# A change to a kernel

A Trainium2 kernel in raw Bass. Each change is traced through the code before it is run; then its result is given, and at the end why.

## The inputs

The reference program's inputs, by name, type and shape:

~~~text
x: float32 [6250, 96]
src: int32 [200000]
dst: int32 [200000]
edge_attr_32: float32 [200000, 32]
L0_gnn_W1: float32 [96, 96]
L0_gnn_b1: float32 [96]
L0_gnn_W2: float32 [96, 96]
L0_gnn_b2: float32 [96]
L0_gnn_ln_in_w: float32 [96]
L0_gnn_ln_in_b: float32 [96]
L0_gnn_ln_out_w: float32 [96]
L0_gnn_ln_out_b: float32 [96]
L1_gnn_W1: float32 [96, 96]
L1_gnn_b1: float32 [96]
L1_gnn_W2: float32 [96, 96]
L1_gnn_b2: float32 [96]
L1_gnn_gamma: float32 [96]
L1_gnn_beta: float32 [96]
L1_gnn_eps: float32 [1]
L2_gnn_W0: float32 [96, 96]
L2_gnn_b0: float32 [96]
L2_gnn_g0: float32 [96]
L2_gnn_be0: float32 [96]
L2_gnn_W1: float32 [96, 96]
L2_gnn_b1: float32 [96]
L2_gnn_g1: float32 [96]
L2_gnn_be1: float32 [96]
L3_gnn_W1_msg: float32 [96, 96]
L3_gnn_W1_edge: float32 [32, 96]
L3_gnn_W1_root: float32 [96, 96]
L3_gnn_b1: float32 [96]
L3_gnn_W2_msg: float32 [96, 96]
L3_gnn_W2_edge: float32 [32, 96]
L3_gnn_W2_root: float32 [96, 96]
L3_gnn_b2: float32 [96]
~~~

## The kernel

This version passes the check below. Parts that the changes do not touch are left out, as marked.

~~~python
from contextlib import ExitStack
import concourse.bass as bass
from concourse import mybir
P = 128
N = 6250
E = 200000
D = 96
DE = 32
NT = (N + P - 1) // P
GT = 4
NG = (NT + GT - 1) // GT
TT = NG * GT
TAIL = N - (NT - 1) * P
QUAD = 4 * P
CH = 16
HALF = CH * P
BODIES = (E + 2 * HALF - 1) // (2 * HALF)
HALVES = 2 * BODIES
EP = HALVES * HALF
SLOTS = 8
# ... lines 21 to 31 stand in the diff
        "L1_gnn_b1", "L1_gnn_b2", "L1_gnn_gamma", "L1_gnn_beta", "L2_gnn_b0", "L2_gnn_g0", "L2_gnn_be0",
        "L2_gnn_b1", "L2_gnn_g1", "L2_gnn_be1", "L3_gnn_b1", "L3_gnn_b2"]
# ... lines 34 to 36 left out
KINDS = [SUM, SUM, SUM, SUM, SUM, MAX, MAX]
def gnn_program(nc, a, out):
    with ExitStack() as ctx:
        def sb(name, shape, dt=F32):
            return ctx.enter_context(nc.sbuf_tensor(name, shape, dt))
        def ps(name, shape, dt=F32):
            return ctx.enter_context(nc.psum_tensor(name, shape, dt))
        def sem(name):
            return ctx.enter_context(nc.semaphore(name))
        table_d = nc.dram_tensor("table_scratch", (NT * P, D), F32, kind="Internal").ap()
# ... lines 47 to 52 stand in the diff
        V = sb("V", [P, TT, D])
        Z = sb("Z", [P, TT, D])
        rows = sb("rows", [P, len(ROWS), D])
        mats = sb("mats", [D, len(MATS), D])
        emats = sb("emats", [DE, 2, D])
        gin_eps = sb("gin_eps", [P, 1])
        iota_i = sb("iota_i", [P, P], I32)
        part_i = sb("part_i", [P, 1], I32)
        iota_f = sb("iota_f", [P, P])
        iota_b = sb("iota_b", [P, P], BF16)
        part_f = sb("part_f", [P, 1])
        ident = sb("ident", [P, P])
        upper = sb("upper", [P, P])
        ones = sb("ones", [P, P])
        real_row = sb("real_row", [P, 1])
        zero_b = sb("zero_b", [P, P], BF16)
        count = sb("count", [P, TT])
        upto = sb("upto", [P, TT])
        colsum = sb("colsum", [P, TT])
        has_edge = sb("has_edge", [P, TT])
        dinv = sb("dinv", [P, TT])
        last_row = sb("last_row", [P, TT], U32)
        last_a = sb("last_a", [P, TT], I32)
        last_b = sb("last_b", [P, TT], I32)
        mean = sb("mean", [P, TT])
        rstd = sb("rstd", [P, TT])
# ... lines 79 to 104 stand in the diff
        psM = ps("psM", [P, QUAD])
        psX = ps("psX", [P, QUAD])
# ... lines 107 to 110 left out
        s_iota = sem("iota_made")
# ... lines 112 to 118 left out
        s_cnt = sem("count_copied")
        s_pre = sem("prefix_done")
        s_v = sem("vector_chain")
        s_to_act = sem("vector_to_scalar")
# ... lines 123 to 141 stand in the diff
        s_yt = sem("linear_transpose_copied")
        s_lm = sem("linear_product_done")
        s_lo = sem("linear_product_copied")
        s_outr = sem("output_ready")
        s_out = sem("output_stored")
        def node(t):
            return t[:, 0:NT, :]
        def per_node(t):
            return t[:, 0:NT].unsqueeze(2).to_broadcast([P, NT, D])
        def per_feature(t):
            return t.unsqueeze(1).to_broadcast([P, NT, D])
# ... lines 153 to 156 left out
        LIN = [(U, "L0_gnn_W1", V), (U, "L0_gnn_W2", V), (U, "L1_gnn_W1", V), (U, "L1_gnn_W2", V),
               (H, "L2_gnn_W0", V), (H, "L2_gnn_W1", V), (H, "L3_gnn_W1_msg", V), (H, "L3_gnn_W1_root", V),
               (H, "L3_gnn_W2_msg", V), (H, "L3_gnn_W2_root", V)]
# ... lines 160 to 170 stand in the diff
                         ).then_inc(s_prev, 16)
            sp.dma_start(X[:, 0:NT - 1, :], a["x"][0:(NT - 1) * P, :].rearrange("(t p) d -> p t d", p=P)
                         ).then_inc(s_x, 16)
            sp.dma_start(X[0:TAIL, NT - 1, :], a["x"][(NT - 1) * P:N, :]).then_inc(s_x, 16)
            for i, name in enumerate(ROWS):
                sp.dma_start(rows[:, i, :], a[name].partition_broadcast(P)).then_inc(s_param, 16)
            for i, name in enumerate(MATS):
                sp.dma_start(mats[:, i, :], a[name]).then_inc(s_param, 16)
            for i, name in enumerate(EDGE_MATS):
                sp.dma_start(emats[:, i, :], a[name]).then_inc(s_param, 16)
            sp.dma_start(gin_eps[:, :], a["L1_gnn_eps"].partition_broadcast(P)).then_inc(s_param, 16)
# ... lines 182 to 207 stand in the diff
                         ).then_inc(s_out, 16)
            sp.dma_start(out[(NT - 1) * P:N, :], X[0:TAIL, NT - 1, :]).then_inc(s_out, 16)
            sp.wait_ge(s_out, 32)
        @block.gpsimd
# ... lines 212 to 239 stand in the diff
            pe.wait_ge(s_const, 1)
            hist = psX[:, 0:64]
            nc.tensor.matmul(hist, zero_b[:, :], zero_b[:, 0:64], start=True, stop=False)
            with pe.Fori(0, BODIES) as it:
                for h in range(2):
                    pe.wait_ge(s_hot, it * 2 + (h + 1))
                    for c in range(CH):
                        last = nc.tensor.matmul(hist, hot_lo[:, h, c, :], hot_hi[:, h, c, :], start=False, stop=False)
                    last.then_inc(s_hotu, 1)
            nc.tensor.matmul(hist, zero_b[:, :], zero_b[:, 0:64], start=False, stop=True).then_inc(s_hist, 1)
# ... lines 250 to 255 stand in the diff
                    pe.wait_ge(s_stage, g + (NG * j + 1))
                    pe.wait_ge(s_yt, g + (NG * j + 1))
                    for t in range(GT):
                        last = nc.tensor.transpose(psT[0:D, t * P:(t + 1) * P], stage[:, t, :], ident[:, :])
                    last.then_inc(s_lt, 1)
                    pe.wait_ge(s_yt, g + (NG * j + 2))
                    pe.wait_ge(s_lo, g + (NG * j + 1))
                    for t in range(GT):
                        last = nc.tensor.matmul(psM[:, t * D:(t + 1) * D], yT[:, t * P:(t + 1) * P], mat(w),
# ... lines 265 to 278 stand in the diff
                        if KINDS[k] == MAX:
                            last = nc.tensor.matmul(psF[b][0:D, c * P:(c + 1) * P], rows_in, ident[:, :],
# ... lines 281 to 295 stand in the diff
                        if s + 1 < SLOTS:
# ... lines 297 to 307 stand in the diff
                        nc.tensor.matmul(psX[:, i * D:(i + 1) * D], ones[:, :], bn_a[:, :], start=True, stop=True
# ... lines 309 to 318 stand in the diff
                act.wait_ge(s_to_act, handed[0])
                call().then_inc(s_from_act, 1)
            def square_and_root():
                from_vector(lambda: nc.scalar.activation(node(Z), node(Z), ACT.Square))
                from_vector(lambda: nc.scalar.activation(rstd[:, 0:NT], rstd[:, 0:NT], ACT.Sqrt))
            def linear(j):
                src, w, dst = LIN[j]
                act.wait_ge(s_lin, j + 1)
                with act.Fori(0, NG) as g:
                    act.wait_ge(s_lt, g + (NG * j + 1))
                    nc.scalar.copy(stage[:, :, :], src[:, bass.ds(g * GT, GT), :]).then_inc(s_stage, 1)
# ... lines 330 to 372 stand in the diff
            linear(6)
            conv(5)
            linear(7)
            linear(8)
            conv(6)
            linear(9)
        @block.vector
        def _(dve):
            chained, handed, to_pe = [0], [0], [0]
            V_ = nc.vector
            def link(ins):
                chained[0] += 1
                ins.then_inc(s_v, 1)
                dve.wait_ge(s_v, chained[0])
            def scalar_turn():
                handed[0] += 1
                dve.sem_inc(s_to_act, 1)
# ... lines 390 to 401 stand in the diff
            V_.tensor_scalar(ident[:, :], iota_f[:, :], part_f[:, 0:1], None, ALU.is_equal)
            V_.tensor_scalar(upper[:, :], iota_f[:, :], part_f[:, 0:1], None, ALU.is_ge)
            V_.tensor_scalar(real_row[:, :], part_f[:, :], float(TAIL), None, ALU.is_lt)
            V_.memset(hot_hi, 0.0).then_inc(s_const, 1)
# ... lines 406 to 411 stand in the diff
            link(V_.tensor_scalar(lo_i, dst_i, 7, None, ALU.logical_shift_right))
            link(V_.tensor_copy(hi_f, lo_i))
            with dve.Fori(0, BODIES) as it:
                for h in range(2):
                    dve.wait_ge(s_hotu, it * 2 + (h + 1))
                    for c in range(CH):
                        e = it * (2 * CH) + (h * CH + c)
                        V_.tensor_scalar(hot_lo[:, h, c, :], iota_b[:, :], lo_f[:, bass.ds(e, 1)], None, ALU.is_equal)
                        last = V_.tensor_scalar(hot_hi[:, h, c, 0:TT], iota_b[:, 0:TT], hi_f[:, bass.ds(e, 1)], None,
                                                ALU.is_equal)
                    last.then_inc(s_hot, 1)
            dve.wait_ge(s_hist, 1)
            V_.tensor_copy(count[:, :], psX[:, 0:TT]).then_inc(s_cnt, 1)
            dve.wait_ge(s_cnt, 1)
            V_.tensor_scalar(has_edge[:, :], count[:, :], 0.0, None, ALU.is_gt)
            link(V_.tensor_scalar(dinv[:, :], count[:, :], 1.0, None, ALU.add))
            scalar_turn()
# ... lines 429 to 437 stand in the diff
            link(V_.tensor_scalar(last_b[:, :], last_a[:, :], P - 1, 4, ALU.bitwise_and, ALU.logical_shift_left))
            V_.tensor_scalar(last_u, last_a[:, :], 7, CH - 1, ALU.logical_shift_right, ALU.bitwise_and)
            link(V_.tensor_scalar(last_a[:, :], last_a[:, :], 11, 11, ALU.logical_shift_right, ALU.logical_shift_left))
# ... lines 441 to 449 stand in the diff
                link(V_.tensor_reduce(mean[:, 0:NT], node(src), AX.X, ALU.add))
                link(V_.tensor_scalar(mean[:, 0:NT], mean[:, 0:NT], 1.0 / D, None, ALU.mult))
                link(V_.tensor_tensor(node(dst), node(src), per_node(mean), ALU.subtract))
                link(V_.tensor_copy(node(Z), node(dst)))
                scalar_turn()
                link(V_.tensor_reduce(rstd[:, 0:NT], node(Z), AX.X, ALU.add))
                link(V_.tensor_scalar(rstd[:, 0:NT], rstd[:, 0:NT], 1.0 / D, EPS, ALU.mult, ALU.add))
# ... lines 457 to 459 left out
                if w is not None:
                    link(V_.tensor_tensor(node(dst), node(dst), per_feature(row(w)), ALU.mult))
                    link(V_.tensor_tensor(node(dst), node(dst), per_feature(row(b)), ALU.add))
                if relu:
                    link(V_.tensor_scalar(node(dst), node(dst), 0.0, None, ALU.max))
            def linear(j):
                dve.sem_inc(s_lin, 1)
                with dve.Fori(0, NG) as g:
                    dve.wait_ge(s_lt, g + (NG * j + 2))
# ... lines 469 to 490 stand in the diff
                link(V_.tensor_tensor(node(dst), node(x), node(y), ALU.add))
            def add_row(t, name):
                link(V_.tensor_tensor(node(t), node(t), per_feature(row(name)), ALU.add))
# ... lines 494 to 500 stand in the diff
            layernorm(H, X, relu=True)
            layernorm(U, H, "L0_gnn_ln_in_w", "L0_gnn_ln_in_b")
            gcn(0, 0, "L0_gnn_b1")
            link(V_.tensor_scalar(node(U), node(U), 0.0, None, ALU.max))
            gcn(1, 1, "L0_gnn_b2")
# ... lines 506 to 512 stand in the diff
            link(V_.tensor_tensor(node(U), node(V), per_feature(row("L1_gnn_b1")), ALU.add))
            link(V_.tensor_scalar(node(U), node(U), 0.0, None, ALU.max))
            linear(3)
            add_row(V, "L1_gnn_b2")
            def clear_tail(t):
                link(V_.tensor_scalar(t[:, NT - 1, :], t[:, NT - 1, :], real_row[:, 0:1], None, ALU.mult))
            def feature_sums(t, i):
                link(V_.tensor_reduce(bn_a[:, :], node(t).rearrange("p t d -> p d t"), AX.X, ALU.add))
                dve.sem_inc(s_to_pe, 1)
# ... lines 522 to 554 left out
            V_.tensor_tensor(node(X), node(X), node(H), ALU.add).then_inc(s_outr, 1)
def kernel(**inputs):
# ... lines 557 to 559 left out
    src = np.pad(np.asarray(inputs["src"]), (0, EP - E))
    dst = np.pad(np.asarray(inputs["dst"]), (0, EP - E), constant_values=N)
    ea = np.pad(np.asarray(inputs["edge_attr_32"]), ((0, EP - E), (0, 0)))
# ... lines 563 to 568 stand in the diff
    aps = {}
    for name, v in arrays.items():
        dt = U32 if name == "src_chunks" else mybir.dt.from_np(v.dtype)
        aps[name] = nc.dram_tensor(f"in_{name}", v.shape, dt, kind="ExternalInput").ap()
    out = nc.dram_tensor("out_x", (N, D), F32, kind="ExternalOutput").ap()
    gnn_program(nc, aps, out)
    r = run_bass_kernel_spmd(nc, [{f"in_{k}": v for k, v in arrays.items()}], core_ids=[0])
    return r.results[0]["out_x"]
~~~

## The check

Each version is built for the chip and then run in the instruction-level simulator with its race detector on. The run must end, and the outputs must be finite and agree with the reference within bounds. A version can fail by a data race, a semaphore race, a deadlock, NaN or inf, wrong values, a read of memory that it has not written, or a refusal by the build. The simulator fills memory that was never written with NaN and refuses most reads of bytes that still belong to an earlier tile.

## Change 1, to the kernel above

~~~diff
--- before.py
+++ after.py
@@ -21,11 +21,21 @@
 EPS = 1e-5
 NEG = -3.38e38
 SUM, MAX = 0, 1
+W = 16
+WPT = P // W
+READ = 5
+KEYW = 1024
+ABLK = NT * P
+SPLIT = (NT + 1) // 2
+RING = 4
+PARTS = 3
+assert NT * W <= KEYW and NT % RING == 1
 ALU = mybir.AluOpType
 ACT = mybir.ActivationFunctionType
 AX = mybir.AxisListType
 F32 = mybir.dt.float32
 BF16 = mybir.dt.bfloat16
+F16 = mybir.dt.float16
 I32 = mybir.dt.int32
 U32 = mybir.dt.uint32
 ROWS = ["L0_gnn_ln_in_w", "L0_gnn_ln_in_b", "L0_gnn_b1", "L0_gnn_b2", "L0_gnn_ln_out_w", "L0_gnn_ln_out_b",
@@ -47,6 +57,8 @@
         scan_d = nc.dram_tensor("scan_scratch", (EP, D), F32, kind="Internal").ap()
         flag_d = [nc.dram_tensor(f"flag_scratch_{n}", (HALVES, HALF), BF16, kind="Internal").ap()
                   for n in ("sum", "max")]
+        keys_d = nc.dram_tensor("edge_keys_scratch", (EP, 2), F32, kind="Internal").ap()
+        adj_d = nc.dram_tensor("adjacency_scratch", (NT * P, ABLK), BF16, kind="Internal").ap()
         X = sb("X", [P, TT, D])
         H = sb("H", [P, TT, D])
         U = sb("U", [P, TT, D])
@@ -79,26 +91,67 @@
         bn_a = sb("bn_a", [P, D])
         bn_b = sb("bn_b", [P, D])
         bn_c = sb("bn_c", [P, D])
-        idx = sb("idx", [P, 2, CH], U32)
-        keep = sb("keep", [D, 2, HALF], BF16)
-        ea = sb("ea", [DE, 2, HALF])
-        ring = sb("ring", [P, SLOTS * 4, D])
-        scan = sb("scan", [D, 2, QUAD])
-        stored = sb("stored", [P, 2, CH, D])
+        window_of = sb("window_of", [P, P])
+        part_w = sb("part_w", [P, 1])
+        same_window = sb("same_window", [P, P])
+        before_i = sb("before_i", [P, TT], I32)
+        first_edge = sb("first_edge", [1, WPT * TT], I32)
+        real_count = sb("real_count", [P, TT])
+        excess = sb("excess", [P, 4])
+        excess_row = sb("excess_row", [1, P])
+        regular_f = sb("regular_f", [1, 1])
+        regular_i = sb("regular_i", [1, 1], I32)
         stage = sb("stage", [P, GT, D])
         yT = sb("yT", [D, GT * P])
+        region = sb("region", [P, (RING * ABLK + NT * PARTS * D) // 2])
+        used = [0]
+        def carve(parts, shape, dt=F32):
+            size = 1
+            for n in shape:
+                size *= n
+            words = size // (2 if dt == BF16 else 1)
+            piece = region[0:parts, used[0]:used[0] + words]
+            used[0] += words
+            if dt != F32:
+                piece = piece.bitcast(dt)
+            names = "abcd"[:len(shape)]
+            return piece.rearrange(f"p ({' '.join(names)}) -> p {' '.join(names)}",
+                                   **{n: v for n, v in zip(names[1:], shape[1:])})
+        adj = carve(P, [RING, NT, P], BF16)
+        parts = carve(P, [NT, PARTS, D], BF16)
+        used[0] = 0
+        idx = carve(P, [2, CH], U32)
+        keep = carve(D, [2, HALF], BF16)
+        ea = carve(DE, [2, HALF])
+        ring = carve(P, [SLOTS * 4, D])
+        scan = carve(D, [2, QUAD])
+        stored = carve(P, [2, CH, D])
+        used[0] = 0
+        hot_lo = carve(P, [2, CH, P], BF16)
+        hot_hi = carve(P, [2, CH, 64], BF16)
+        same = carve(HALVES, [HALF], BF16)
+        newseg = carve(HALVES, [HALF], BF16)
+        src_i = carve(HALVES, [HALF], I32)
+        key_i = carve(HALVES, [HALF], I32)
+        key_t = carve(HALVES, [HALF], I32)
+        set_up_end = used[0]
+        place_h = carve(P, [NT * W], BF16).bitcast(F16)
+        window_key = carve(P, [NT * WPT])
+        place_i = carve(P, [NT * W], I32)
+        window_key_i = carve(P, [NT * WPT], I32)
+        used[0] = 0
+        built = carve(P, [2, NT, P], BF16)
+        hot_src = carve(P, [2, READ, P], BF16)
+        hot_key = carve(P, [2, READ, NT * W], BF16)
+        keys = carve(P, [WPT, READ, 2])
+        assert used[0] <= set_up_end
         dst_i = H[:, :, :].rearrange("p t d -> p (t d)").bitcast(I32)[:, 0:HALVES * CH]
         lo_i = H[:, :, :].rearrange("p t d -> p (t d)").bitcast(I32)[:, HALVES * CH:2 * HALVES * CH]
         lo_f = U[:, :, :].rearrange("p t d -> p (t d)")[:, 0:HALVES * CH]
         hi_f = U[:, :, :].rearrange("p t d -> p (t d)")[:, HALVES * CH:2 * HALVES * CH]
         cur_i = V[:, :, :].rearrange("p t d -> p (t d)").bitcast(I32)[0:HALVES, 0:HALF]
         prev_i = V[:, :, :].rearrange("p t d -> p (t d)").bitcast(I32)[0:HALVES, HALF:2 * HALF]
-        same = Z[:, :, :].rearrange("p t d -> p (t d)")[0:HALVES, 0:HALF].bitcast(BF16)[:, 0:HALF]
-        newseg = Z[:, :, :].rearrange("p t d -> p (t d)")[0:HALVES, HALF:2 * HALF].bitcast(BF16)[:, 0:HALF]
-        hot_lo = ring[:, :, :].rearrange("p c d -> p (c d)").bitcast(BF16)[:, 0:2 * CH * P].rearrange(
-            "p (h c m) -> p h c m", h=2, c=CH)
-        hot_hi = stored[:, :, :, :].rearrange("p h c d -> p h (c d)").bitcast(BF16)[:, :, 0:CH * 64].rearrange(
-            "p h (c m) -> p h c m", m=64)
+        edge_keys = Z[:, :, :].rearrange("p t d -> p (t d)")[0:HALVES, 0:2 * HALF].rearrange("p (e k) -> p e k", k=2)
         psF = [ps(f"psF{i}", [P, QUAD]) for i in range(2)]
         psB = [ps(f"psB{i}", [P, QUAD]) for i in range(2)]
         psT = ps("psT", [P, QUAD])
@@ -123,19 +176,39 @@
         s_from_act = sem("scalar_to_vector")
         s_to_pe = sem("vector_to_tensor")
         s_from_pe = sem("tensor_to_vector")
-        s_tbl = sem("table_ready")
-        s_tblw = sem("table_written")
-        s_idx = [sem(f"idx_landed_{h}") for h in range(2)]
-        s_keep = [sem(f"keep_landed_{h}") for h in range(2)]
-        s_ea = [sem(f"edge_attr_landed_{h}") for h in range(2)]
-        s_g = [sem(f"gathered_{s}") for s in range(SLOTS)]
-        s_turn = sem("gather_turns")
-        s_fwd = sem("feature_major_done")
-        s_scan = sem("scan_done")
-        s_back = sem("edge_major_done")
-        s_evac = sem("edge_major_copied")
-        s_st = [sem(f"scan_stored_{h}") for h in range(2)]
-        s_agg = sem("aggregates_landed")
+        s_src = sem("src_loaded")
+        s_keys = sem("edge_keys_made")
+        s_keysw = sem("edge_keys_written")
+        s_before = sem("edges_before_made")
+        s_first = sem("first_edges_moved")
+        s_mode = sem("mode_decided")
+        s_kl = [sem(f"keys_landed_{j}") for j in range(WPT)]
+        s_hotw = sem("window_one_hots_made")
+        s_win = sem("window_counts_done")
+        s_wev = sem("window_counts_copied")
+        s_ast = [sem(f"adjacency_stored_{h}") for h in range(2)]
+        s_at = [sem(f"adjacency_landed_{r}") for r in range(RING)]
+        s_parts = sem("parts_ready")
+        s_dag = sem("product_done")
+        s_dev = sem("product_summed")
+        s_turn = sem("turns")
+        class EdgeSems:
+            def __init__(self, kind):
+                self.tbl = sem(f"{kind}_table_ready")
+                self.tblw = sem(f"{kind}_table_written")
+                self.idx = [sem(f"{kind}_idx_landed_{h}") for h in range(2)]
+                self.keep = [sem(f"{kind}_keep_landed_{h}") for h in range(2)]
+                self.ea = [sem(f"{kind}_edge_attr_landed_{h}") for h in range(2)]
+                self.g = [sem(f"{kind}_gathered_{s}") for s in range(SLOTS)]
+                self.fwd = sem(f"{kind}_feature_major_done")
+                self.scan = sem(f"{kind}_scan_done")
+                self.back = sem(f"{kind}_edge_major_done")
+                self.evac = sem(f"{kind}_edge_major_copied")
+                self.st = [sem(f"{kind}_scan_stored_{h}") for h in range(2)]
+                self.agg = sem(f"{kind}_aggregates_landed")
+        edge_sems = [EdgeSems("sum"), EdgeSems("max")]
+        def conv_sems(k):
+            return edge_sems[KINDS[k]], k - (5 if KINDS[k] == MAX else 0)
         s_lin = sem("linear_input_ready")
         s_stage = sem("linear_staged")
         s_lt = sem("linear_transposed")
@@ -160,11 +233,19 @@
         STEPS = [("lin", 0), ("conv", 0), ("lin", 1), ("conv", 1), ("conv", 2), ("lin", 2), ("lin", 3),
                  ("lin", 4), ("conv", 3), ("lin", 5), ("conv", 4),
                  ("lin", 6), ("conv", 5), ("lin", 7), ("lin", 8), ("conv", 6), ("lin", 9)]
+        def adj_tile(d):
+            return adj_d.rearrange("(d p) m -> d p m", p=P)[bass.ds(d, 1), :, :].rearrange("a p m -> p (a m)")
+        def tile_pairs(eng, step):
+            with eng.Fori(0, NT // 2) as i:
+                for buf in range(2):
+                    step(i * 2 + buf, buf, i)
+            step(NT - 1, 0, NT // 2)
         block = ctx.enter_context(nc.Block())
         @block.sync
         def _(sp):
             sp.dma_start(dst_i, a["dst_chunks"].rearrange("h p c -> p h c")).then_inc(s_dst, 16)
             sp.dma_start(cur_i, a["dst_line"].rearrange("(h e) -> h e", e=HALF)).then_inc(s_prev, 16)
+            sp.dma_start(src_i, a["src_line"].rearrange("(h e) -> h e", e=HALF)).then_inc(s_src, 16)
             sp.wait_ge(s_v, 2)
             sp.dma_start(prev_i[0:1, 1:HALF], a["dst_line"][0:HALF - 1].unsqueeze(0)).then_inc(s_prev, 16)
             sp.dma_start(prev_i[1:HALVES, :], a["dst_line"][HALF - 1:EP - 1].rearrange("(h e) -> h e", e=HALF)
@@ -182,26 +263,70 @@
             sp.wait_ge(s_flag, 1)
             sp.dma_start(flag_d[SUM], same).then_inc(s_flagw, 16)
             sp.dma_start(flag_d[MAX], newseg).then_inc(s_flagw, 16)
+            sp.wait_ge(s_keys, 1)
+            sp.dma_start(keys_d.rearrange("(h e) k -> h (e k)", e=HALF), edge_keys.rearrange("p e k -> p (e k)")
+                         ).then_inc(s_keysw, 16)
+            sp.wait_ge(s_before, 1)
+            for j in range(WPT):
+                sp.dma_start(first_edge[0:1, j * TT:(j + 1) * TT], before_i[W * j:W * j + 1, :]).then_inc(s_first, 16)
             sp.wait_ge(s_flagw, 32)
+            sp.wait_ge(s_keysw, 16)
+            sp.wait_ge(s_first, 16 * WPT)
+            sp.wait_ge(s_mode, 1)
+            mode = sp.value_load(regular_i[0:1, 0:1], min_val=0, max_val=1)
+            def build_loads():
+                def load_windows(d, buf, turn):
+                    for j in range(WPT):
+                        sp.wait_ge(s_hotw, d * WPT + (j + 1))
+                        sp.sem_inc(s_turn, 1)
+                        first = sp.value_load(first_edge[0:1, bass.ds(d + j * TT, 1)], min_val=0,
+                                              max_val=EP - READ * P)
+                        sp.dma_start(keys[:, j, :, :].rearrange("p c k -> p (c k)"),
+                                     keys_d[bass.ds(first, READ * P), :].rearrange("(p c) k -> p (c k)", c=READ)
+                                     ).then_inc(s_kl[j], 16)
+                tile_pairs(sp, load_windows)
+                sp.wait_ge(s_ast[0], 16 * (NT // 2 + 2))
+                sp.wait_ge(s_ast[1], 16 * (NT // 2 + 1))
+            def product_loads(k):
+                sp.wait_ge(s_dag, NT * k + RING)
+                with sp.Fori(0, NT // RING) as i:
+                    for r in range(RING):
+                        d = sp.snap(i * RING + r)
+                        sp.wait_ge(s_dag, i * RING + (NT * k + r + 1))
+                        sp.sem_inc(s_turn, 1)
+                        sp.dma_start(adj[:, r, :, :].rearrange("p t c -> p (t c)"), adj_tile(d)
+                                     ).then_inc(s_at[r], 16)
+                sp.wait_ge(s_dag, NT * k + NT)
+                sp.dma_start(adj[:, 0, :, :].rearrange("p t c -> p (t c)"), adj_tile(NT - 1)
+                             ).then_inc(s_at[0], 16)
             def conv_loads(k):
                 kind = KINDS[k]
-                sp.wait_ge(s_tbl, k + 1)
+                s_, n = conv_sems(k)
+                base = 8 * BODIES * n
+                sp.wait_ge(s_.tbl, n + 1)
                 sp.dma_start(table_d.rearrange("(t p) d -> p t d", p=P), node(H if k == 2 else V)
-                             ).then_inc(s_tblw, 16)
+                             ).then_inc(s_.tblw, 16)
                 with sp.Fori(0, BODIES) as it:
                     for h in range(2):
                         half = sp.snap(it * 2 + h)
-                        sp.wait_ge(s_fwd, it * 8 + (8 * BODIES * k + 4 * h + 4))
-                        sp.wait_ge(s_scan, it * 8 + (8 * BODIES * k + 4 * h + 4))
+                        sp.wait_ge(s_.fwd, it * 8 + (base + 4 * h + 4))
+                        sp.wait_ge(s_.scan, it * 8 + (base + 4 * h + 4))
                         sp.sem_inc(s_turn, 1)
                         sp.dma_start(idx[:, h, :], a["src_chunks"][bass.ds(half, 1), :, :].rearrange("a p c -> p (a c)")
-                                     ).then_inc(s_idx[h], 16)
+                                     ).then_inc(s_.idx[h], 16)
                         sp.dma_start(keep[:, h, :], flag_d[kind][bass.ds(half, 1), :].rearrange("a e -> (a e)")
-                                     .partition_broadcast(D)).then_inc(s_keep[h], 16)
+                                     .partition_broadcast(D)).then_inc(s_.keep[h], 16)
                         if kind == MAX:
                             sp.dma_start(ea[:, h, :], a["edge_attr_halves"][bass.ds(half, 1), :, :].rearrange(
-                                "a f e -> f (a e)")).then_inc(s_ea[h], 16)
-            for k in range(len(KINDS)):
+                                "a f e -> f (a e)")).then_inc(s_.ea[h], 16)
+            with sp.If(mode == 1):
+                build_loads()
+                for k in range(5):
+                    product_loads(k)
+            with sp.Else():
+                for k in range(5):
+                    conv_loads(k)
+            for k in (5, 6):
                 conv_loads(k)
             sp.wait_ge(s_outr, 1)
             sp.dma_start(out[0:(NT - 1) * P, :].rearrange("(t p) d -> p t d", p=P), X[:, 0:NT - 1, :]
@@ -212,28 +337,41 @@
         def _(pool):
             nc.gpsimd.iota(iota_i[:, :], pattern=[[1, P]], base=0, channel_multiplier=0).then_inc(s_iota, 1)
             nc.gpsimd.iota(part_i[:, :], pattern=[[0, 1]], base=0, channel_multiplier=1).then_inc(s_iota, 1)
-            for k in range(len(KINDS)):
-                pool.wait_ge(s_tblw, 16 * (k + 1))
+            nc.gpsimd.iota(place_i, pattern=[[1, NT * W]], base=0, channel_multiplier=0).then_inc(s_iota, 1)
+            nc.gpsimd.iota(window_key_i, pattern=[[KEYW, NT * WPT]], base=0, channel_multiplier=0).then_inc(s_iota, 1)
+            pool.wait_ge(s_mode, 1)
+            mode = pool.value_load(regular_i[0:1, 0:1], min_val=0, max_val=1)
+            def gathers(k):
+                s_, n = conv_sems(k)
+                pool.wait_ge(s_.tblw, 16 * (n + 1))
                 with pool.Fori(0, BODIES) as it:
                     for h in range(2):
-                        pool.wait_ge(s_idx[h], it * 16 + (16 * BODIES * k + 16))
-                        pool.wait_ge(s_fwd, it * 8 + (8 * BODIES * k + 4 * h + 4))
+                        pool.wait_ge(s_.idx[h], it * 16 + (16 * BODIES * n + 16))
+                        pool.wait_ge(s_.fwd, it * 8 + (8 * BODIES * n + 4 * h + 4))
                         pool.sem_inc(s_turn, 1)
                         for c in range(CH):
                             nc.gpsimd.indirect_dma_start(
                                 ring[:, h * CH + c, :], None, table_d,
                                 bass.IndirectOffsetOnAxis(ap=idx[:, h, c:c + 1], axis=0)
-                            ).then_inc(s_g[4 * h + c // 4], 16)
-                pool.wait_ge(s_st[0], 16 * (BODIES * (k + 1) + 1))
-                pool.wait_ge(s_st[1], 16 * (BODIES * (k + 1) + 1))
+                            ).then_inc(s_.g[4 * h + c // 4], 16)
+                pool.wait_ge(s_.st[0], 16 * (BODIES * (n + 1) + 1))
+                pool.wait_ge(s_.st[1], 16 * (BODIES * (n + 1) + 1))
                 for t in range(NT):
                     nc.gpsimd.indirect_dma_start(
                         Z[:, t, :], None, scan_d, bass.IndirectOffsetOnAxis(ap=last_row[:, t:t + 1], axis=0)
-                    ).then_inc(s_agg, 16)
+                    ).then_inc(s_.agg, 16)
+            with pool.If(mode == 0):
+                for k in range(5):
+                    gathers(k)
+            for k in (5, 6):
+                gathers(k)
         @block.tensor
         def _(pe):
-            pe.sem_inc(s_fwd, 8)
-            pe.sem_inc(s_back, 2)
+            for s_ in edge_sems:
+                pe.sem_inc(s_.fwd, 8)
+                pe.sem_inc(s_.back, 2)
+            pe.sem_inc(s_win, 2)
+            pe.sem_inc(s_dag, RING)
             pe.sem_inc(s_hotu, 2)
             pe.sem_inc(s_lt, 1)
             pe.sem_inc(s_lm, 1)
@@ -250,6 +388,43 @@
             pe.wait_ge(s_cnt, 1)
             nc.tensor.matmul(psT[:, 0:TT], upper[:, :], count[:, :], start=True, stop=True)
             nc.tensor.matmul(psM[:, 0:TT], ones[:, :], count[:, :], start=True, stop=True).then_inc(s_pre, 1)
+            pe.wait_ge(s_cnt, 2)
+            nc.tensor.matmul(psX[:, 64:64 + TT], same_window[:, :], real_count[:, :], start=True, stop=True
+                             ).then_inc(s_pre, 1)
+            pe.wait_ge(s_cnt, 3)
+            nc.tensor.transpose(psX[0:1, 256:256 + P], excess[:, 2:3], ident[:, :]).then_inc(s_pre, 1)
+            pe.wait_ge(s_mode, 1)
+            mode = pe.value_load(regular_i[0:1, 0:1], min_val=0, max_val=1)
+            def build():
+                pe.wait_ge(s_keysw, 16)
+                def count_windows(d, buf, turn):
+                    for j in range(WPT):
+                        b = j % 2
+                        pe.wait_ge(s_hotw, d * WPT + (j + WPT + 1))
+                        pe.wait_ge(s_wev, d * WPT + (j + 1))
+                        for c in range(READ):
+                            nc.tensor.matmul(psF[b][:, 0:SPLIT * W], hot_src[:, b, c, :], hot_key[:, b, c, 0:SPLIT * W],
+                                             start=(c == 0), stop=(c == READ - 1))
+                            last = nc.tensor.matmul(psB[b][:, 0:(NT - SPLIT) * W], hot_src[:, b, c, :],
+                                                    hot_key[:, b, c, SPLIT * W:NT * W],
+                                                    start=(c == 0), stop=(c == READ - 1))
+                        last.then_inc(s_win, 1)
+                tile_pairs(pe, count_windows)
+            def product(k):
+                pe.wait_ge(s_parts, k + 1)
+                def tile(i, r, landed):
+                    pe.wait_ge(s_at[r], landed)
+                    pe.wait_ge(s_dev, i * RING + (NT * k + r + 1))
+                    for t in range(NT):
+                        last = nc.tensor.matmul(psF[r % 2][:, 0:PARTS * D], adj[:, r, t, :],
+                                                parts[:, t, :, :].rearrange("p s d -> p (s d)"),
+                                                start=(t == 0), stop=(t == NT - 1))
+                    last.then_inc(s_dag, 1)
+                full = NT // RING
+                with pe.Fori(0, full) as i:
+                    for r in range(RING):
+                        tile(i, r, i * 16 + 16 * ((full + (r == 0)) * k + 1))
+                tile(full, 0, 16 * (full + 1) * (k + 1))
             def linear(j):
                 src, w, dst = LIN[j]
                 with pe.Fori(0, NG) as g:
@@ -265,14 +440,15 @@
                                                 start=True, stop=True)
                     last.then_inc(s_lm, 1)
             def conv(k):
-                base = 8 * BODIES * k
+                s_, n = conv_sems(k)
+                base = 8 * BODIES * n
                 def feature_major(it, s):
                     h, q, b = s // 4, s % 4, s % 2
-                    pe.wait_ge(s_scan, it * 8 + (base + s + 7))
-                    pe.wait_ge(s_g[s], it * 64 + (64 * BODIES * k + 64))
+                    pe.wait_ge(s_.scan, it * 8 + (base + s + 7))
+                    pe.wait_ge(s_.g[s], it * 64 + (64 * BODIES * n + 64))
                     if KINDS[k] == MAX:
-                        pe.wait_ge(s_ea[h], it * 16 + (16 * BODIES * (k - 5) + 16))
-                        nc.tensor.matmul(psF[b][0:D, :], emats[:, k - 5, :], ea[:, h, q * QUAD:(q + 1) * QUAD],
+                        pe.wait_ge(s_.ea[h], it * 16 + (16 * BODIES * n + 16))
+                        nc.tensor.matmul(psF[b][0:D, :], emats[:, n, :], ea[:, h, q * QUAD:(q + 1) * QUAD],
                                          start=True, stop=False)
                     for c in range(4):
                         rows_in = ring[:, 4 * s + c, :]
@@ -281,15 +457,15 @@
                                                     start=False, stop=(c == 3))
                         else:
                             last = nc.tensor.transpose(psF[b][0:D, c * P:(c + 1) * P], rows_in, ident[:, :])
-                    last.then_inc(s_fwd, 1)
+                    last.then_inc(s_.fwd, 1)
                 def edge_major(it, s):
                     b = s % 2
-                    pe.wait_ge(s_scan, it * 8 + (base + s + 9))
-                    pe.wait_ge(s_evac, it * 8 + (base + s + 1))
+                    pe.wait_ge(s_.scan, it * 8 + (base + s + 9))
+                    pe.wait_ge(s_.evac, it * 8 + (base + s + 1))
                     for c in range(4):
                         last = nc.tensor.transpose(psB[b][:, c * D:(c + 1) * D], scan[:, b, c * P:(c + 1) * P],
                                                    ident[0:D, 0:D])
-                    last.then_inc(s_back, 1)
+                    last.then_inc(s_.back, 1)
                 with pe.Fori(0, BODIES) as it:
                     feature_major(it, 0)
                     for s in range(SLOTS):
@@ -297,11 +473,18 @@
                             feature_major(it, s + 1)
                         edge_major(it, s)
             pe.wait_ge(s_param, 16 * (len(ROWS) + len(MATS) + len(EDGE_MATS) + 1))
+            with pe.If(mode == 1):
+                build()
             for what, n in STEPS:
                 if what == "lin":
                     linear(n)
+                elif KINDS[n] == MAX:
+                    conv(n)
                 else:
-                    conv(n)
+                    with pe.If(mode == 1):
+                        product(n)
+                    with pe.Else():
+                        conv(n)
                 if (what, n) == ("lin", 3):
                     for i in range(2):
                         pe.wait_ge(s_to_pe, i + 1)
@@ -309,10 +492,14 @@
                                          ).then_inc(s_from_pe, 1)
         @block.scalar
         def _(act):
-            act.sem_inc(s_evac, 2)
+            for s_ in edge_sems:
+                act.sem_inc(s_.evac, 2)
+                act.sem_inc(s_.st[0], 16)
+                act.sem_inc(s_.st[1], 16)
             act.sem_inc(s_lo, 1)
-            act.sem_inc(s_st[0], 16)
-            act.sem_inc(s_st[1], 16)
+            act.sem_inc(s_wev, 2)
+            act.sem_inc(s_ast[0], 16)
+            act.sem_inc(s_ast[1], 16)
             handed = [0]
             def from_vector(call):
                 handed[0] += 1
@@ -330,43 +517,66 @@
                     act.wait_ge(s_lm, g + (NG * j + 2))
                     nc.scalar.copy(dst[:, bass.ds(g * GT, GT), :],
                                    psM[:, 0:GT * D].rearrange("p (t d) -> p t d", d=D)).then_inc(s_lo, 1)
+            def build():
+                def collect(d, buf, turn):
+                    act.wait_ge(s_ast[buf], turn * 16 + 16)
+                    for j in range(WPT):
+                        b, at = j % 2, j * W
+                        act.wait_ge(s_win, d * WPT + (j + 3))
+                        nc.scalar.copy(built[:, buf, 0:SPLIT, at:at + W],
+                                       psF[b][:, 0:SPLIT * W].rearrange("p (t w) -> p t w", w=W))
+                        nc.scalar.copy(built[:, buf, SPLIT:NT, at:at + W],
+                                       psB[b][:, 0:(NT - SPLIT) * W].rearrange("p (t w) -> p t w", w=W)
+                                       ).then_inc(s_wev, 1)
+                    act.wait_ge(s_wev, d * WPT + (WPT + 2))
+                    act.dma_start(adj_tile(d), built[:, buf, :, :].rearrange("p t c -> p (t c)")
+                                  ).then_inc(s_ast[buf], 16)
+                tile_pairs(act, collect)
             def conv(k):
-                base = 8 * BODIES * k
+                s_, n = conv_sems(k)
+                base = 8 * BODIES * n
                 with act.Fori(0, BODIES) as it:
                     for s in range(SLOTS):
                         h, q, b = s // 4, s % 4, s % 2
                         if q == 0:
-                            act.wait_ge(s_st[h], it * 16 + (16 * BODIES * k + 16))
-                        act.wait_ge(s_back, it * 8 + (base + s + 3))
+                            act.wait_ge(s_.st[h], it * 16 + (16 * BODIES * n + 16))
+                        act.wait_ge(s_.back, it * 8 + (base + s + 3))
                         nc.scalar.copy(stored[:, h, q * 4:(q + 1) * 4, :],
-                                       psB[b][:, 0:4 * D].rearrange("p (c d) -> p c d", d=D)).then_inc(s_evac, 1)
+                                       psB[b][:, 0:4 * D].rearrange("p (c d) -> p c d", d=D)).then_inc(s_.evac, 1)
                         if q == 3:
-                            act.wait_ge(s_evac, it * 8 + (base + s + 3))
+                            act.wait_ge(s_.evac, it * 8 + (base + s + 3))
                             act.dma_start(
                                 scan_d.rearrange("(i p c) d -> i p (c d)", p=P, c=CH)[bass.ds(it * 2 + h, 1), :, :]
                                 .rearrange("a p m -> p (a m)"),
-                                stored[:, h, :, :].rearrange("p c d -> p (c d)")).then_inc(s_st[h], 16)
+                                stored[:, h, :, :].rearrange("p c d -> p (c d)")).then_inc(s_.st[h], 16)
             from_vector(lambda: nc.scalar.activation(dinv[:, 0:NT], dinv[:, 0:NT], ACT.Sqrt))
+            act.wait_ge(s_mode, 1)
+            mode = act.value_load(regular_i[0:1, 0:1], min_val=0, max_val=1)
+            with act.If(mode == 1):
+                build()
+            def sums(k):
+                with act.If(mode == 0):
+                    conv(k)
             square_and_root()
             square_and_root()
             linear(0)
-            conv(0)
+            sums(0)
             linear(1)
-            conv(1)
+            sums(1)
             square_and_root()
             square_and_root()
-            conv(2)
+            sums(2)
             linear(2)
             linear(3)
             from_vector(lambda: nc.scalar.activation(node(Z), node(Z), ACT.Square))
             from_vector(lambda: nc.scalar.activation(bn_b[:, :], bn_b[:, :], ACT.Sqrt))
             square_and_root()
             linear(4)
-            conv(3)
+            sums(3)
             from_vector(lambda: nc.scalar.activation(node(U), node(U), ACT.Tanh))
             square_and_root()
             linear(5)
-            conv(4)
+            sums(4)
             from_vector(lambda: nc.scalar.activation(node(U), node(U), ACT.Tanh))
             square_and_root()
             square_and_root()
@@ -390,12 +600,16 @@
                 dve.wait_ge(s_from_act, handed[0])
             link(V_.memset(prev_i[0:1, 0:1], -1))
             link(V_.memset(X[:, :, :], 0.0))
-            dve.sem_inc(s_scan, 8)
+            for s_ in edge_sems:
+                dve.sem_inc(s_.scan, 8)
+            dve.sem_inc(s_hotw, WPT)
+            dve.sem_inc(s_dev, 2)
             dve.sem_inc(s_yt, 1)
-            V_.memset(scan[:, :, :], 0.0)
             V_.memset(zero_b[:, :], 0.0)
             V_.memset(ones[:, :], 1.0)
-            dve.wait_ge(s_iota, 2)
+            dve.wait_ge(s_iota, 4)
+            V_.tensor_copy(place_h, place_i)
+            V_.tensor_copy(window_key, window_key_i)
             V_.tensor_copy(iota_f[:, :], iota_i[:, :])
             V_.tensor_copy(iota_b[:, :], iota_i[:, :])
             link(V_.tensor_copy(part_f[:, :], part_i[:, :]))
@@ -406,6 +620,18 @@
             dve.wait_ge(s_prev, 48)
             link(V_.tensor_tensor(same, cur_i, prev_i, ALU.is_equal))
             V_.tensor_scalar(newseg, same, -NEG, NEG, ALU.mult, ALU.add).then_inc(s_flag, 1)
+            dve.wait_ge(s_src, 16)
+            window_bits, key_bits, place_bits = W.bit_length() - 1, KEYW.bit_length() - 1, 7
+            link(V_.tensor_scalar(key_i, cur_i, window_bits, key_bits, ALU.logical_shift_right,
+                                  ALU.logical_shift_left))
+            link(V_.tensor_scalar(key_t, cur_i, W - 1, None, ALU.bitwise_and))
+            link(V_.tensor_tensor(key_i, key_i, key_t, ALU.bitwise_or))
+            link(V_.tensor_scalar(key_t, src_i, place_bits, window_bits, ALU.logical_shift_right,
+                                  ALU.logical_shift_left))
+            link(V_.tensor_tensor(key_i, key_i, key_t, ALU.bitwise_or))
+            link(V_.tensor_copy(edge_keys[:, :, 0], key_i))
+            link(V_.tensor_scalar(key_t, src_i, P - 1, None, ALU.bitwise_and))
+            V_.tensor_copy(edge_keys[:, :, 1], key_t).then_inc(s_keys, 1)
             dve.wait_ge(s_dst, 16)
             link(V_.tensor_scalar(lo_i, dst_i, P - 1, None, ALU.bitwise_and))
             link(V_.tensor_copy(lo_f, lo_i))
@@ -429,9 +655,30 @@
             V_.reciprocal(dinv[:, 0:NT], dinv[:, 0:NT])
             dve.wait_ge(s_pre, 1)
             link(V_.tensor_copy(colsum[:, :], psM[:, 0:TT]))
+            link(V_.tensor_copy(real_count[:, :], count[:, :]))
+            link(V_.tensor_scalar(real_count[:, NT - 1:NT], real_count[:, NT - 1:NT], real_row[:, 0:1], None, ALU.mult))
+            link(V_.tensor_scalar(last_b[:, 0:1], part_i[:, :], window_bits, None, ALU.logical_shift_right))
+            link(V_.tensor_copy(part_w[:, :], last_b[:, 0:1]))
+            link(V_.tensor_scalar(iota_i[:, :], iota_i[:, :], window_bits, None, ALU.logical_shift_right))
+            link(V_.tensor_copy(window_of[:, :], iota_i[:, :]))
+            V_.tensor_scalar(same_window[:, :], window_of[:, :], part_w[:, 0:1], None, ALU.is_equal
+                             ).then_inc(s_cnt, 1)
+            dve.wait_ge(s_pre, 2)
+            link(V_.tensor_reduce(excess[:, 0:1], psX[:, 64:64 + TT], AX.X, ALU.max))
+            link(V_.tensor_reduce(excess[:, 1:2], real_count[:, :], AX.X, ALU.max))
+            link(V_.tensor_scalar(excess[:, 0:1], excess[:, 0:1], float(READ * P), None, ALU.subtract))
+            link(V_.tensor_scalar(excess[:, 1:2], excess[:, 1:2], 256.0, None, ALU.subtract))
+            V_.tensor_tensor(excess[:, 2:3], excess[:, 0:1], excess[:, 1:2], ALU.max).then_inc(s_cnt, 1)
+            dve.wait_ge(s_pre, 3)
+            link(V_.tensor_reduce(regular_f[:, :], psX[0:1, 256:256 + P], AX.X, ALU.max))
+            link(V_.tensor_scalar(regular_f[:, :], regular_f[:, :], 0.0, None, ALU.is_le))
+            link(V_.tensor_copy(regular_i[:, :], regular_f[:, :]))
             link(V_.tensor_tensor_scan(upto[:, :], ones[:, 0:TT], colsum[:, :], 0.0, ALU.mult, ALU.add))
             link(V_.tensor_tensor(upto[:, :], upto[:, :], colsum[:, :], ALU.subtract))
             link(V_.tensor_tensor(upto[:, :], upto[:, :], psT[:, 0:TT], ALU.add))
+            link(V_.tensor_tensor(colsum[:, :], upto[:, :], count[:, :], ALU.subtract))
+            link(V_.tensor_scalar(colsum[:, :], colsum[:, :], float(EP - READ * P), None, ALU.min))
+            V_.tensor_copy(before_i[:, :], colsum[:, :]).then_inc(s_before, 1)
             link(V_.tensor_scalar(upto[:, :], upto[:, :], 1.0, 0.0, ALU.subtract, ALU.max))
             link(V_.tensor_copy(last_a[:, :], upto[:, :]))
             last_u = last_row[:, :].bitcast(I32)
@@ -441,9 +688,28 @@
             link(V_.tensor_tensor(last_u, last_u, last_b[:, :], ALU.bitwise_or))
             link(V_.tensor_tensor(last_u, last_u, last_a[:, :], ALU.bitwise_or))
             dve.wait_ge(s_flagw, 32)
+            dve.wait_ge(s_keysw, 16)
             link(V_.memset(H[:, :, :], 0.0))
             link(V_.memset(U[:, :, :], 0.0))
             link(V_.memset(V[:, :, :], 0.0))
+            dve.sem_inc(s_mode, 1)
+            mode = dve.value_load(regular_i[0:1, 0:1], min_val=0, max_val=1)
+            def build():
+                def one_hots(d, buf, turn):
+                    for j in range(WPT):
+                        b = j % 2
+                        dve.wait_ge(s_kl[j], d * 16 + 16)
+                        dve.wait_ge(s_win, d * WPT + (j + 1))
+                        for c in range(READ):
+                            V_.tensor_scalar(hot_src[:, b, c, :], iota_b[:, :], keys[:, j, c, 1:2], None, ALU.is_equal)
+                            last = V_.tensor_scalar(hot_key[:, b, c, :], place_h, window_key[:, bass.ds(d * WPT + j, 1)],
+                                                    keys[:, j, c, 0:1], ALU.add, ALU.is_equal)
+                        last.then_inc(s_hotw, 1)
+                tile_pairs(dve, one_hots)
+                dve.wait_ge(s_ast[0], 16 * (NT // 2 + 2))
+                dve.wait_ge(s_ast[1], 16 * (NT // 2 + 1))
+            with dve.If(mode == 1):
+                build()
             dve.wait_ge(s_x, 32)
             dve.wait_ge(s_param, 16 * (len(ROWS) + len(MATS) + len(EDGE_MATS) + 1))
             def layernorm(dst, src, w=None, b=None, relu=False):
@@ -469,22 +735,52 @@
                     dve.wait_ge(s_lm, g + (NG * j + 1))
                     V_.tensor_copy(yT[:, :], psT[0:D, :]).then_inc(s_yt, 1)
                 dve.wait_ge(s_lo, NG * (j + 1) + 1)
+            def product(k):
+                table = node(H if k == 2 else V)
+                link(V_.tensor_copy(parts[:, :, 0, :], table))
+                link(V_.tensor_tensor(node(Z), table, parts[:, :, 0, :], ALU.subtract))
+                link(V_.tensor_copy(parts[:, :, 1, :], node(Z)))
+                link(V_.tensor_tensor(node(Z), node(Z), parts[:, :, 1, :], ALU.subtract))
+                V_.tensor_copy(parts[:, :, 2, :], node(Z)).then_inc(s_parts, 1)
+                def tile(i, r, d):
+                    dve.wait_ge(s_dag, i * RING + (NT * k + r + RING + 1))
+                    V_.tensor_reduce(Z[:, d, :].rearrange("p a d -> p (a d)"),
+                                     psF[r % 2][:, 0:PARTS * D].rearrange("p (s d) -> p d s", d=D), AX.X, ALU.add
+                                     ).then_inc(s_dev, 1)
+                with dve.Fori(0, NT // RING) as i:
+                    for r in range(RING):
+                        tile(i, r, bass.ds(i * RING + r, 1))
+                tile(NT // RING, 0, slice(NT - 1, NT))
+                dve.wait_ge(s_dev, NT * (k + 1) + 2)
             def conv(k):
-                base = 8 * BODIES * k
+                s_, n = conv_sems(k)
+                if n == 0:
+                    link(V_.memset(scan[:, :, :], 0.0))
+                base = 8 * BODIES * n
                 op0, op1 = (ALU.add, ALU.max) if KINDS[k] == MAX else (ALU.mult, ALU.add)
-                dve.sem_inc(s_tbl, 1)
+                dve.sem_inc(s_.tbl, 1)
                 with dve.Fori(0, BODIES) as it:
                     for s in range(SLOTS):
                         h, q, b = s // 4, s % 4, s % 2
                         if q == 0:
-                            dve.wait_ge(s_keep[h], it * 16 + (16 * BODIES * k + 16))
-                        dve.wait_ge(s_fwd, it * 8 + (base + s + 9))
-                        dve.wait_ge(s_back, it * 8 + (base + s + 1))
-                        dve.wait_ge(s_scan, it * 8 + (base + s + 8))
+                            dve.wait_ge(s_.keep[h], it * 16 + (16 * BODIES * n + 16))
+                        dve.wait_ge(s_.fwd, it * 8 + (base + s + 9))
+                        dve.wait_ge(s_.back, it * 8 + (base + s + 1))
+                        dve.wait_ge(s_.scan, it * 8 + (base + s + 8))
                         V_.tensor_tensor_scan(scan[:, b, :], keep[:, h, q * QUAD:(q + 1) * QUAD], psF[b][0:D, :],
-                                              scan[:, 1 - b, QUAD - 1:QUAD], op0, op1).then_inc(s_scan, 1)
-                dve.wait_ge(s_agg, 16 * NT * (k + 1))
+                                              scan[:, 1 - b, QUAD - 1:QUAD], op0, op1).then_inc(s_.scan, 1)
+                dve.wait_ge(s_.agg, 16 * NT * (n + 1))
                 link(V_.tensor_tensor(node(Z), node(Z), per_node(has_edge), ALU.mult))
+            def sums(k):
+                before = chained[0]
+                with dve.If(mode == 1):
+                    product(k)
+                after = chained[0]
+                chained[0] = before
+                with dve.Else():
+                    conv(k)
+                    dve.sem_inc(s_v, after - chained[0])
+                chained[0] = after
             def scale(t):
                 link(V_.tensor_tensor(node(t), node(t), per_node(dinv), ALU.mult))
             def add(dst, x, y):
@@ -494,7 +790,7 @@
             def gcn(j, k, bias):
                 linear(j)
                 scale(V)
-                conv(k)
+                sums(k)
                 add(U, Z, V)
                 scale(U)
                 add_row(U, bias)
@@ -506,7 +802,7 @@
             layernorm(H, U, "L0_gnn_ln_out_w", "L0_gnn_ln_out_b")
             add(X, X, H)
             layernorm(H, X, relu=True)
-            conv(2)
+            sums(2)
             link(V_.tensor_scalar(gin_eps[:, :], gin_eps[:, :], 1.0, None, ALU.add))
             link(V_.scalar_tensor_tensor(node(U), node(H), gin_eps[:, 0:1], node(Z), ALU.mult, ALU.add))
             linear(2)
@@ -563,6 +859,7 @@
     arrays = {name: np.ascontiguousarray(inputs[name]) for name in ["x", "L1_gnn_eps"] + ROWS + MATS + EDGE_MATS}
     arrays["src_chunks"] = np.ascontiguousarray(src.reshape(HALVES, CH, P).transpose(0, 2, 1))
     arrays["dst_chunks"] = np.ascontiguousarray(dst.reshape(HALVES, CH, P).transpose(0, 2, 1))
+    arrays["src_line"] = src
     arrays["dst_line"] = dst
     arrays["edge_attr_halves"] = np.ascontiguousarray(ea.reshape(HALVES, HALF, DE).transpose(0, 2, 1))
     nc = bacc.Bacc("TRN2", target_bir_lowering=False, num_devices=1)
~~~

### Trace

1. The diff, hunk by hunk.
 - Constants: W=16, WPT=8, READ=5, KEYW=1024, ABLK=6272, SPLIT=25, RING=4, PARTS=3, F16.
 - DRAM: `keys_d`, `adj_d`.
 - SBUF: separate idx/keep/ea/ring/scan/stored become pieces of `region`, carved in four overlapping layouts; `same`/`newseg` leave Z and `edge_keys` takes Z.
 - Semaphores: new ones, and two `EdgeSems` sets replacing one.
 - SP: `src_line`, keys and first-edge transfers, `build_loads`, `product_loads`, If/Else.
 - Pool: two iotas, gathers under `mode == 0`.
 - PE: window sums and a transpose in psX, `build`, `product` on psF.
 - ACT: `build`, `sums`.
 - DVE: keys, mode decision, `before_i`, `build`, `product`, `sums`.
 - Host: `src_line`.

2. Numbers: NT=49, TT=52, BODIES=49, HALVES=98, EP=200704. The assert holds: 49*16=784 <= 1024 and 49 % 4 = 1.

3. Does SBUF hold? Region is 19600 words, 78400 B. X, H, U, V, Z are 99840 B. Rows, mats and emats are 6912+3840+768. Six 128-column 4-byte squares besides `same_window` and the two bf16 ones come to about 4 KB, TT-wide tiles 2.5 KB, bn 1.2 KB, first_edge 1.7 KB, stage and yT 3.6 KB. The total is near 203.3 KB against about 213 KB usable by the Trainium skill's SBUF page. It fits by over 9 KB.

4. Layouts in words. Products: adj 0..12544, parts 12544..19600, exactly the end. Edge layout ends at 13344. Set-up ends at 11264, then place_h, window_key, place_i, window_key_i up to 13224. Build: built 0..6272, hot_src to 6912, hot_key to 10832, keys to 10912 <= 11264. So place_h and window_key survive the build.

5. Can ACT write `built` while `same`/`newseg` are still being stored? ACT waits `s_mode`; DVE raises it after `s_flagw` 32, `s_keysw` 16 and linked memsets. The histogram's PE reads ended at `s_hist`. Closed.

6. Keys. Key = (dst>>4)<<10 | (src>>7)<<4 | (dst&15); src>>7 <= 48, so the low part is <= 783. `place_h` holds 0..783, exact in fp16. window_key reaches 391*1024=400384 < 2^24, exact in fp32. Both pointer scalars are fp32, the shared dtype that the Vector page demands. Padding dst 6250 falls in window 390, place 10, a node past N; finite and not output.

7. First edges. upto minus count is the number of edges before a node; `before_i[W*j]` goes to `first_edge[j*TT..]`, read at d + j*TT. Clamp 200064: window 391 starts at 200704, is clamped and finds only foreign keys, hence zeros. Would window 390 be shifted by the clamp? Its excess test admits at most 640 real edges, and the clamped read still covers up to EP, so every real edge from there is inside. All eight DMAs share `s_first`, but only the total 128 is awaited.

8. Mode decision. PE's matmul to psX[:, 64:116] follows `s_cnt` 2, after count left psX; the transpose follows `s_cnt` 3, after the linked reduction of psX. Its input excess[:,2:3] carries the increment. `s_pre` 1, 2, 3 are each raised after the previous handshake. `regular_i` is linked before the `s_mode` increment. Either branch value must work; the values on each engine are the same load.

9. Build counters, n = 8d+j. SP waits `s_hotw` >= n+1, init 8: keys slot j was consumed at n-8. DVE waits `s_kl[j]` 16(d+1) and `s_win` >= n+1, init 2: hot buffer of n-2 was consumed. PE waits `s_hotw` n+9 and `s_wev` n+1. ACT waits `s_win` n+3. n=0: PE needs 9 and 1, gets 8+1 and 2. n=391: PE needs 400, the final total 8+392. Before storing, ACT waits `s_wev` 8d+10 = 2+8(d+1). Each `s_kl[j]` has one DMA in flight, as the DMA page asks.

10. `s_ast`: buffer 0 has 25 stores, total 16*26 = 16*(24+2); buffer 1 has 24, total 16*25. Reuse waits turn*16+16 match the init 16. PSUM widths 400 and 384 stay in one bank; starts at c==0 in separate banks psF[b] and psB[b].

11. Product, tile d=4i+r. SP: `s_dag` >= 49k+d+1 with init 4 means tile d-4 is done. Tile 48 waits 49k+49, slot 0. `s_at[0]` gets 13 loads a product and the others 12, matching `full + (r == 0)`; the last wait is 16*13*(k+1). DVE waits 49k+d+5.

12. psF parity over products: tile 48 uses psF[0] and so does the next tile 0. PE's `s_dev` >= 49(k+1)+1 leaves tile 48 possibly unread. A collision? PE first waits `s_parts` k+2, raised only after DVE's wait `s_dev` 49(k+1)+2. Closed. That same wait protects parts from being overwritten.

13. adj overwrites the build buffers: SP's final `s_ast` waits follow ACT, hence PE, hence DVE's last hot reads including place_h. DVE writes parts after its own `s_ast` waits. Orientation: built[src, t, dst] as lhsT gives dst rows. Counts <= 256 are exact in bf16, and three bf16 parts carry the fp32 value.

14. `sums` on DVE: product links 4 times; the Else branch links 2 (n=0) or 1 and adds 2 or 3 to `s_v`, so both end at before+4. No scalar turn lies inside.

15. MAX convolutions after mode 1: n=0 and 1, each set seeded (fwd 8, back 2, evac 2, st 16, scan 8). Could the scan memset or the idx/keep/ea loads hit live adj? DVE has passed `s_dev` for product 4, so PE's reads and the loads are over; SP waits `s_.tbl`, which DVE raises afterwards. The memset gives scan its first carry, so no stale bits enter it. Gathers wait `tblw`, and PE waits `g` before writing psF.

16. Call sites in the omitted DVE lines for sums 3 and 4 are not printed; ACT's and PE's order fits `gcn`, which calls `sums`. Semaphores number 100 of the 256 on the core, of which some are reserved.

17. Forecast: no fault is met. The riskiest access is PE's first write to psF[0] of the next product, closed by `pe.wait_ge(s_parts, k + 1)` with `dve.wait_ge(s_dev, NT * (k + 1) + 2)`. Residual doubt lies in builder rules for branches and register loads on PE, and in the unprinted calls.

Verdict before the run: it passes the check (chance of passing: 82 in 100).

### Result

The version passed the check.

## Why change 1 passed

A near version failed with a data race:

~~~text
RaceCondition: Single-core race (core 0)
READ(region) without proper synchronization with prior op WRITE(region) which is DVE instruction #7595, but this READ is only synchronized with DVE instructions through #7594.
Prior Instruction I-9386 : DVE Memset wait:S[linear_product_copied]>=92 out=[dt.float32@region_set+9248:[[19600, 96], [1, 1024]]] mode=Const constant=0 
[cut]
~~~

From that version to this one:

~~~diff
--- before.py
+++ after.py
@@ -756,5 +756,5 @@
                 s_, n = conv_sems(k)
                 if n == 0:
-                    V_.memset(scan[:, :, :], 0.0)
+                    link(V_.memset(scan[:, :, :], 0.0))
                 base = 8 * BODIES * n
                 op0, op1 = (ALU.add, ALU.max) if KINDS[k] == MAX else (ALU.mult, ALU.add)
~~~

The easiest place to break is the first scan after the moved memset. `scan` is now carved from `region`, so its zeroing sits inside `conv`, directly ahead of the loop. The first trip (s=0) writes `scan[:, 0, :]` and reads `scan[:, 1, QUAD - 1:QUAD]` as its carry. Its waits do not cover the memset: `dve.wait_ge(s_.scan, it * 8 + (base + s + 8))` asks for 8, which the start-up seed `dve.sem_inc(s_.scan, 8)` already gives, and the keep, fwd and back waits concern other producers, none of which had waited for the memset's completion: `dve.sem_inc(s_.tbl, 1)`, which starts the keep and fwd chains, is no completion signal for an unwaited memset.

`link(V_.memset(scan[:, :, :], 0.0))` supplies the missing order: it increments `s_v` and DVE waits for it.

The near version drops only that link. Its message names a DVE Memset at `region_set+9248`, 96 partitions by 1024 words. The carve sum 32+2048+4096+3072 = 9248 is `scan`. The wait of 92 = 13*7+1 is the end of `linear(6)`, so this is `conv(5)`. The reader is cut; it is likely the first `tensor_tensor_scan`, synchronized only through #7594, one short of #7595.

The rule comes from the message and the Trainium skill's VectorE page: queue order and DRAIN do not make a same-engine read-after-write safe. In the old kernel the memset stood at start-up, with linked DVE instructions waited for after it.

On a chip. No chip run of this version is shown, and a pass in the simulator leaves that open.

The trace in hindsight. The forecast was right, but the deciding line was not tested as an ordering. Step 14 counted the link (2 links for n=0) only for the `s_v` balance, and step 15 said "The memset gives scan its first carry" without asking what makes the scan wait for it. Step 17 ranked psF[0] as riskiest instead. Steps 16 and 17 left the unprinted call sites open; the pass settles them, and the builder's handling of the branches, for the simulated input. The mode is not printed, but it is one value, so one branch of each sum was not run. In mode 0 the unlinked memset would already stand in `conv(0)`, so a message that names `conv(5)` points to mode 1.

To carry over. When an initialization moves from start-up to just before its first use on the same Vector queue, check that a wait or an explicit drain covers that instruction itself; first-trip waits that are already satisfied by a seeded semaphore do not cover it.
